# A change to a kernel

A Trainium2 kernel in raw Bass. Each change is traced through the code before it is run; then its result is given, and at the end why.

## The inputs

From the reference program:

~~~python
kernel_name = 'mk_gps_d2_gnn_r16_e8c618'
~~~

The reference program's inputs, by name, type and shape:

~~~text
x: float32 [3125, 256]
src: int32 [100000]
dst: int32 [100000]
edge_type_64: int32 [100000]
edge_weight: float32 [100000]
edge_weight_n2: float32 [100000]
L0_gnn_query_emb: float32 [256]
L0_gnn_Wq: float32 [256, 256]
L0_gnn_bq: float32 [256]
L0_gnn_Wk: float32 [256, 256]
L0_gnn_bk: float32 [256]
L0_gnn_Wv: float32 [256, 256]
L0_gnn_bv: float32 [256]
L0_gnn_rel_w: float32 [64, 64]
L0_gnn_Wo: float32 [256, 256]
L0_gnn_bo: float32 [256]
L0_gnn_gamma: float32 [256]
L0_gnn_beta: float32 [256]
L0_mix_Wq: float32 [4, 256, 256]
L0_mix_Wk: float32 [4, 256, 256]
L0_mix_Wv: float32 [4, 256, 256]
L0_mix_Wo: float32 [4, 256, 256]
L0_mix_bo: float32 [4, 256]
L0_mix_ln1_g: float32 [4, 256]
L0_mix_ln1_b: float32 [4, 256]
L0_mix_W1: float32 [4, 256, 1024]
L0_mix_b1: float32 [4, 1024]
L0_mix_W2: float32 [4, 1024, 256]
L0_mix_b2: float32 [4, 256]
L0_mix_ln2_g: float32 [4, 256]
L0_mix_ln2_b: float32 [4, 256]
L0_ffn_gate_w: float32 [256, 16]
L0_ffn_gate_b: float32 [16]
L0_ffn_w1: float32 [16, 256, 512]
L0_ffn_w2: float32 [16, 256, 512]
L0_ffn_w3: float32 [16, 512, 256]
L1_gnn_gamma: float32 [256]
L1_gnn_beta: float32 [256]
L1_gnn_W_in: float32 [256, 256]
L1_gnn_b_in: float32 [256]
L1_gnn_W_out: float32 [256, 256]
L1_gnn_b_out: float32 [256]
L1_gnn_W_x2i: float32 [512, 512]
L1_gnn_b_x2i: float32 [512]
L1_gnn_W_h2h: float32 [256, 512]
L1_mix_Wqkv: float32 [1536, 256]
L1_mix_Wout: float32 [256, 512]
L1_mix_bout: float32 [256]
L1_ffn_attention_mask: float32 [8, 1, 1, 256]
L1_ffn_wr: float32 [256, 1]
L1_ffn_br: float32 [1]
L1_ffn_w1: float32 [256, 1024]
L1_ffn_b1: float32 [1024]
L1_ffn_w2: float32 [1024, 256]
L1_ffn_b2: float32 [256]
~~~

## The kernel

This version passes the check below. Parts that the changes do not touch are left out, as marked.

~~~python
import struct
import concourse.bass as bass
from concourse import mybir
from contextlib import ExitStack
F32 = mybir.dt.float32
BF16 = mybir.dt.bfloat16
I32 = mybir.dt.int32
ALU = mybir.AluOpType
ACT = mybir.ActivationFunctionType
AX = mybir.AxisListType
ds = bass.ds
N = 3125
D = 256
P = 128
NT = -(-N // P)
TAIL = N - (NT - 1) * P
NU = 4
E = 100000
EP = P
EW = E // EP
EU = -(-E // EP)
EC = -(-EU // 8) * 8
# ... lines 23 to 25 left out
ROW = 4
UB = 8
BESIDE = (32, 154, 172, 76)
FRONTS = (tuple(range(0, NT, 2)), tuple(range(12, NT)), (5, 7, 9, 10, 11, 13, 15, 16, 17, 19, 21, 23, 24), tuple(t for t in range(4, NT) if t % 6 != 4))
BACKS = ((3, 3, 3, 3, 2), (3, 3, 3, 3, 2), (3, 3, 3, 3, 2), ())
# ... lines 31 to 40 stand in the diff
RB = 220
SR = RB // 2
MT = 8
NP = NT * P
CELLS = NP * NP
BARE = (4095 << 6) | (1 << 30)
FAR = struct.unpack("<f", struct.pack("<I", 0x7F03FFC0))[0]
# ... lines 48 to 53 stand in the diff
def need(eng, sem, value):
    if not isinstance(value, int) or value > 0:
        eng.wait_ge(sem, value)
# ... lines 57 to 65 left out
def at(t):
    return ds(t, 1)
class LinAtt:
    LH, LD = 8, 64
# ... lines 70 to 73 left out
        sb = lambda name, shape, dt=F32: k.sb(c, "l_" + name, shape, dt)
# ... lines 75 to 102 left out
    def mask(self, pool):
        LD, v = self.LD, self.heads(self.bd[:, :])
        pool.affine_select(out=v, in_=self.heads(self.k.ones[:, :]), compare_op=ALU.is_ge, fill=0.0,
                           base=0, pattern=[[-LD, P // LD], [0, LD]], channel_multiplier=1)
        pool.drain()
        pool.affine_select(out=v, in_=v, compare_op=ALU.is_ge, fill=0.0,
                           base=LD - 1, pattern=[[LD, P // LD], [0, LD]], channel_multiplier=-1).then_inc(self.s_bd, 1)
# ... lines 110 to 124 left out
    def spread(self, dve, j):
        LH, LD = self.LH, self.LD
# ... lines 127 to 254 left out
class Kernel:
# ... lines 256 to 258 left out
        self.sems, self.live = None, []
    def sb(self, ctx, name, shape, dt=F32):
        return ctx.enter_context(self.nc.sbuf_tensor(name, shape, dt))
# ... lines 262 to 269 left out
    def stage(self, build, *args):
        with ExitStack() as self.sems:
            self.live = []
            build(*args)
            with self.nc.Block() as block:
                @block.gpsimd
                def _(pool):
                    for s in self.live:
                        pool.sem_clear(s)
    def dram(self, name, shape, dt=F32):
        return self.nc.dram_tensor(name, shape, dt, kind="Internal").ap()
    def constants(self):
# ... lines 282 to 292 left out
        with scratch, nc.Block() as block:
            @block.gpsimd
            def _(pool):
# ... lines 296 to 300 left out
                pool.affine_select(out=identf[:, :], in_=identf[:, :], compare_op=ALU.not_equal, fill=1.0,
                                   base=0, pattern=[[-1, P]], channel_multiplier=1).then_inc(c_set, 1)
                pool.affine_select(out=lower[:, :], in_=ones[:, :], compare_op=ALU.is_gt, fill=0.0,
                                   base=0, pattern=[[1, P]], channel_multiplier=-1)
# ... lines 305 to 331 left out
    def open_up(self):
        nc, a, XN, RES = self.nc, self.a, self.XN, self.RES
        n = self.sem
        x_in, x_st, x_sd, x_xn, x_set, z_tail = (n(f"x_{x}") for x in ("in", "st", "sd", "xn", "set", "z"))
        s_in, s_pin, s_io, s_cp, s_ior = (n(f"q_{x}") for x in ("in", "pin", "io", "cp", "ior"))
        s_oh, s_hs, s_cnt, s_hd = (n(f"q_{x}") for x in ("oh", "hs", "cnt", "hd"))
        s_p0, s_w1, s_p1, s_bo, s_own, s_pad = (n(f"q_{x}") for x in ("p0", "w1", "p1", "bo", "own", "pad"))
        s_cf, s_ct, s_cr, s_cd, s_park, s_rec = (n(f"q_{x}") for x in ("cf", "ct", "cr", "cd", "park", "rec"))
        HC, HL, HH = 28, 64, N // 64 + 1
        NB = EC // (2 * HC)
        K, SG, SP = self.KEYS, self.SG, self.SP
        with ExitStack() as c:
            sb = lambda name, shape, dt=F32: self.sb(c, "q_" + name, shape, dt)
            X, st = sb("x", [P, NT, D]), sb("stats", [P, NT, 6])
# ... lines 346 to 355 left out
            CNT, FOLD = sb("cnt", [P, 2 * NT]), sb("fold", [P, 2, P])
# ... lines 357 to 362 left out
            with nc.Block() as block:
# ... lines 364 to 373 left out
                def _(pool):
# ... lines 375 to 380 left out
                    pool.affine_select(out=v, in_=self.ones[:, :].rearrange("p (h d) -> p h d", d=32), compare_op=ALU.is_ge, fill=0.0,
                                       base=0, pattern=[[-32, P // 32], [0, 32]], channel_multiplier=1)
                    pool.drain()
                    pool.affine_select(out=v, in_=v, compare_op=ALU.is_ge, fill=0.0,
                                       base=31, pattern=[[32, P // 32], [0, 32]], channel_multiplier=-1)
# ... lines 386 to 398 left out
                def _(dve):
# ... lines 400 to 420 left out
                    live = lambda x: x[0:EP, 0:EC]
# ... lines 422 to 464 left out
                    for j in range(2):
                        rows = slice(j * HL, j * HL + HL)
# ... lines 467 to 493 left out
                def _(act):
# ... lines 495 to 510 left out
                    for h in range(2):
# ... lines 512 to 520 left out
                        for q in range(4 * h, min(4 * h + 4, -(-EC // P))):
                            rows = min(P, EC - q * P)
# ... lines 523 to 532 left out
                def _(pe):
                    pe.wait_ge(s_cf, 1)
                    for q in range(-(-EC // P)):
                        rows = min(P, EC - q * P)
# ... lines 537 to 547 left out
                    halves = CNT[:, :].rearrange("p (t w) -> p w t", w=2)
# ... lines 549 to 577 left out
    def sort_on_dve(self, dve):
        g, halves = 0, 0
# ... lines 580 to 607 left out
        g, halves = 0, 0
# ... lines 609 to 630 left out
        g, halves = 0, 0
# ... lines 632 to 666 left out
        rows = NP // FILL
# ... lines 668 to 675 left out
        s_tr, s_tt, s_mm = (self.sem(f"p_{x}") for x in ("tr", "tt", "mm"))
        s_kv, s_vq = self.sem("p_kv"), self.sem("p_vq")
        s_out = [self.sem(f"p_out{i}") for i in range(2)]
        s_in, s_lin, s_st, s_sf, s_rt, s_half, s_re, s_th, s_tp = (self.sem(f"k_{x}") for x in ("in", "lin", "st", "sf", "rt", "half", "re", "th", "tp"))
# ... lines 680 to 844 left out
        s_set, s_rel, s_oh, s_q, s_k, s_sc, s_d, s_ex, s_va, s_vw, s_a, s_ev = (n(f"a_{x}") for x in (
            "set", "rel", "oh", "q", "k", "sc", "d", "ex", "va", "vw", "a", "ev"))
# ... lines 847 to 849 left out
        s_got, s_out = self.soft_sems("a_got", UB), self.soft_sems("a_out", AU)
# ... lines 851 to 1076 left out
    def att_nodes(self):
        nc = self.nc
        MROW, ACC, NDR = self.MROW, self.ACC, self.NDR
# ... lines 1080 to 1082 left out
        s_oh, s_sc, s_pv, s_acc = (n(f"n_{x}") for x in ("oh", "sc", "pv", "acc"))
        s_xn = n("n_xn")
        s_ld = [n(f"n_ld{i}") for i in range(2)]
        HW = HEADS * (HD + 1)
        NR, PACE, LEAD = SW // ROW, 62, 4
        with ExitStack() as c:
            sb = lambda name, shape, dt=F32: self.sb(c, "n_" + name, shape, dt)
            AR, oh = sb("AR", [P, 2, UB, HW]), sb("oh", [P, UB, P])
            MT, SCN = sb("MT", [P, HEADS, NR]), sb("SCN", [P, 2, HEADS, NR])
# ... lines 1092 to 1300 left out
    def att_out(self):
        nc, a = self.nc, self.a
        ACC, XN, RES = self.ACC, self.XN, self.RES
# ... lines 1304 to 1306 left out
        s_x, s_xr, s_in, s_row, s_tr, s_tt, s_mm, s_g, s_st, s_sd = (n(f"o_{x}") for x in ("x", "xr", "in", "row", "tr", "tt", "mm", "g", "st", "sd"))
        s_rd, s_own = n("o_rd"), n("o_own")
        s_vs = [n(f"o_vs{g}") for g in range(NT // 5)]
        with ExitStack() as c:
            sb = lambda name, shape, dt=F32: self.sb(c, "o_" + name, shape, dt)
            pb = lambda name, shape, dt=F32: self.pb(c, "o_" + name, shape, dt)
            X, VS = sb("X", [P, NT, D]), sb("VS", [P, NT, D])
            W, gamma = sb("W", [P, 2, D]), sb("gamma", [P, D])
            none, rden = sb("none", [P, NT, HEADS]), sb("rden", [P, NT, HEADS])
            row, rowT = sb("rows", [P, 2, D]), sb("rowT", [P, 2, 2, P])
# ... lines 1317 to 1320 left out
            with nc.Block() as block:
# ... lines 1322 to 1339 left out
                def _(dve):
# ... lines 1341 to 1346 left out
                    def step(i, u):
                        on, t, r = tile(i, u, 0, NU, NT)
                        if on:
# ... lines 1350 to 1353 left out
                            bare = none[:, at(t), :].squeeze(1).bitcast(I32).unsqueeze(2).to_broadcast([P, HEADS, HD])
# ... lines 1355 to 1430 left out
    def mix0(self):
# ... lines 1432 to 1442 left out
        with ExitStack() as c:
            sb = lambda name, shape, dt=F32: self.sb(c, "m_" + name, shape, dt)
            pb = lambda name, shape, dt=F32: self.pb(c, "m_" + name, shape, dt)
            Wqkv, Wo, brow, st, bd = self.Wqkv, self.Wo, self.brow, self.rst, self.bd
            g1, b1, g2, b2, bf = (self.cols[:, x:x + k] for x, k in ((0, 2), (2, 2), (4, 2), (6, 2), (8, FC)))
            mean, rstd = sb("mean", [P, NT]), sb("rstd", [P, NT])
            row, rowT = sb("rows", [P, 2, D]), sb("rowT", [P, 2, 2, P])
# ... lines 1450 to 1458 left out
            G = QK[:, 0:10, :].rearrange("p t c -> p (t c)").rearrange("p (f n) -> p f n", f=FC)
            hT = QK[:, 10:15, :].rearrange("p t c -> p (t c)")[:, 0:2 * GT * P].rearrange("p (c n) -> p c n", c=2)
            frow = QK[:, 15:18, :].rearrange("p t c -> p (t c)")[:, 0:GT * D].rearrange("p (j d) -> p j d", j=GT)
            crow, same, place = sb("crow", [EP, 2, MT, EP]), sb("same", [EP, 2, 2, MT, EP], BF16), sb("place", [EP, 2, MT])
# ... lines 1463 to 1472 left out
            for layer in range(LAYERS):
# ... lines 1474 to 1479 left out
                base = sum(len(FRONTS[x]) + sum(BACKS[x]) for x in range(layer))
# ... lines 1481 to 1487 left out
                def compare_cells(dve, m):
# ... lines 1489 to 1492 left out
                    for w in range(2):
                        other = self.CELL[:, edges(m)].rearrange("p (q w) -> p q w", w=2)[:, :, 1 - w]
# ... lines 1495 to 1518 left out
                with nc.Block() as block:
                    @block.gpsimd
                    def _(pool):
                        def place(count):
# ... lines 1523 to 1557 left out
                    FRONT, BACK = 16 * 6 * (layer + 1), 16 * 5 * (layer + 1)
                    @block.vector
                    def _(dve):
# ... lines 1561 to 1568 left out
                        def step(i, u):
# ... lines 1570 to 1577 left out
                            if on:
# ... lines 1579 to 1583 left out
                                rows = slice(0, TAIL if t == NT - 1 else P)
# ... lines 1585 to 1646 left out
                        def rows(g):
# ... lines 1648 to 1748 left out
                    def _(pe):
# ... lines 1750 to 1779 left out
                        def step(i, u):
                            on, t, r = tile(i, u, 0, NU, NT)
                            if on:
# ... lines 1783 to 1787 left out
                                rows = slice(0, TAIL if final else P)
# ... lines 1789 to 1857 left out
    def norm_rows(self, dve, mean, rstd, s_st, s_sd, s_xn):
        self.finish_stats(dve, self.rst, mean, rstd, NT).then_inc(s_st, 1)
        dve.wait_ge(s_sd, 1)
        dve.reciprocal(rstd, rstd)
        dve.drain()
        for t in range(NT):
            dve.tensor_scalar(self.XN[:, t, :], self.RES[:, t, :], mean[:, t:t + 1], rstd[:, t:t + 1], ALU.subtract, ALU.mult).then_inc(s_xn, 1)
    def root(self, act, rstd, s_st, s_sd):
        act.wait_ge(s_st, 1)
        act.activation(rstd, rstd, ACT.Sqrt, bias=self.eps[:, :]).then_inc(s_sd, 1)
    def load_expert(self, eng, t, e, part):
        r, a = t % 4, self.a
        if part:
            eng.dma_start(self.W3[:, r, :, :], a["L0_ffn_w3"][at(e), :, :].squeeze(0).rearrange("(c p) f -> p c f", p=P)).then_inc(self.s_w3[r], 16)
        else:
            eng.dma_start(self.W1[:, r, :, :], a["L0_ffn_w1"][at(e), :, :].squeeze(0).rearrange("(c p) f -> p c f", p=P)).then_inc(self.s_w[r], 16)
            eng.dma_start(self.W2[:, r, :, :], a["L0_ffn_w2"][at(e), :, :].squeeze(0).rearrange("(c p) f -> p c f", p=P)).then_inc(self.s_w[r], 16)
    def route(self, ctx, xs_tab):
        nc, a, XN = self.nc, self.a, self.XN
        n = self.sem
        self.XTILE = XTILE = self.sb(ctx, "XTILE", [1, XT], I32)
        self.IDX, self.TOKEN = (self.sb(ctx, x, [P, XT], I32) for x in ("IDX", "TOKEN"))
        self.MINE = self.sb(ctx, "MINE", [P, XT])
# ... lines 1881 to 1888 stand in the diff
            pb = lambda name, shape, dt=F32: self.pb(c, "r_" + name, shape, dt)
            gw, gb = sb("gw", [P, 2, NX]), sb("gb", [P, NX])
            rowT = sb("rowT", [P, 2, 2, P])
# ... lines 1892 to 1894 left out
            m1, m2, ix, sf = (sb(x, [P, NT]) for x in ("m1", "m2", "ix", "sf"))
            TOT, CUM = sb("TOT", [P, NX, NT]), sb("CUM", [P, NX, NT])
# ... lines 1897 to 1903 stand in the diff
            pt = [pb(f"pt{b}", [P, 2, P]) for b in range(2)]
            pl = [pb(f"pl{b}", [P, NX]) for b in range(2)]
            ppf, ptot = pb("ppf", [P, NT, NX]), pb("ptot", [P, NT, NX])
            pid = pb("pid", [P, 512])
# ... lines 1908 to 1910 left out
            with nc.Block() as block:
                @block.sync
# ... lines 1913 to 1919 stand in the diff
                        sp.wait_ge(s_xn, g * 5 + 5)
                        sp.dma_start(slots[:, part, 0:D], XN[:, part, :]).then_inc(s_park, 16)
                    regs = [sp.alloc_register(f"r_x{j}") for j in range(4)]
                    sp.wait_ge(s_xt, 1)
                    sp.load(regs, XTILE[0:1, 0:4])
                    first = [sp.snap(g, min_val=0, max_val=NX - 1) for g in regs]
                    for part in range(2):
# ... lines 1927 to 1934 stand in the diff
                    dve.memset(xt[:, :], 0.0)
# ... lines 1936 to 1942 stand in the diff
                    dve.wait_ge(s_in, 32)
                    def step(i, u):
                        on, t, r = tile(i, u, 0, NU, NT)
                        if on:
                            dve.wait_ge(s_mm, t + 1)
                            dve.tensor_tensor(LG[:, at(t), :], pl[r % 2][:, :], gb[:, :], ALU.add).then_inc(s_lg, 1)
                    steps(dve, NT, NU, 0, step)
                    dve.drain()
                    for m, oh in ((m1, OH1), (m2, OH2)):
                        dve.tensor_reduce(m[:, :], LG[:, :, :], AX.X, ALU.max)
                        dve.drain()
                        dve.tensor_tensor(TMP[:, :, :], LG[:, :, :], wide(m[:, :]), ALU.is_lt)
# ... lines 1955 to 1965 left out
                    dve.tensor_tensor(m2[:, :], m2[:, :], m1[:, :], ALU.subtract).then_inc(s_d, 1)
                    dve.tensor_tensor(OH[:, :, :], OH1[:, :, :], OH2[:, :, :], ALU.add).then_inc(s_oh, 1)
                    dve.wait_ge(s_e, 1)
# ... lines 1969 to 1993 left out
                    for e in range(1, NX):
                        dve.scalar_tensor_tensor(out=xt[:, :], in0=self.iota_t[0:1, 0:XT], scalar=tb[0:1, e:e + 1], in1=xt[:, :], op0=ALU.is_ge, op1=ALU.add)
                        dve.drain()
                    dve.tensor_copy(XTILE[:, :], xt[:, :]).then_inc(s_xt, 1)
                    dve.tensor_scalar(tb[:, :], tb[:, :], float(P), None, ALU.mult)
# ... lines 1999 to 2002 left out
                    for j, oh in enumerate((OH1, OH2)):
                        dve.tensor_tensor(FIRST[:, :, :], TMP[:, :, :], oh[:, :, :], ALU.mult)
                        dve.drain()
                        dve.tensor_reduce(SLF[:, j, :], FIRST[:, :, :], AX.X, ALU.add)
                        dve.drain()
                        last = dve.tensor_copy(META[:, :, j], SLF[:, j, :])
                    last.then_inc(s_meta, 1)
                    dve.drain()
                    dve.tensor_scalar(SLF[:, :, NT - 1], SLF[:, :, NT - 1], self.lower[:, TAIL:TAIL + 1], inside[:, :], ALU.mult, ALU.add)
                    dve.drain()
                    dve.tensor_copy(SLI[:, :, :], SLF[:, :, :])
# ... lines 2014 to 2020 left out
                    for q in range(2 * NT // CW):
                        part = slice(q * CW, q * CW + CW)
                        over = lambda x, w: flat(x)[:, part].unsqueeze(2).to_broadcast([P, CW, w])
                        dve.tensor_tensor(OT[:, part, :], self.iota_t[:, 0:XT].unsqueeze(1).to_broadcast([P, CW, XT]), over(HIGH, XT), ALU.is_equal)
                        dve.tensor_tensor(OL[:, part, :], self.iota_t[:, :].unsqueeze(1).to_broadcast([P, CW, P]), over(LOW7, P), ALU.is_equal)
# ... lines 2026 to 2035 stand in the diff
                    def step(i, u):
                        on, t, r = tile(i, u, 0, NU, NT)
                        if on:
                            act.wait_ge(s_tr, t + 1)
                            need(act, s_mm, t - 1)
                            act.activation(rowT[:, r % 2, :, :], pt[r % 2][:, :, :], ACT.Copy).then_inc(s_tt, 1)
                    steps(act, NT, NU, 0, step)
                    act.wait_ge(s_d, 1)
                    act.activation(m2[:, :], m2[:, :], ACT.Exp).then_inc(s_e, 1)
                @block.tensor
                def _(pe):
                    pe.wait_ge(s_in, 32)
                    def step(i, u):
                        on, t, r = tile(i, u, 0, NU, NT)
                        if on:
                            b = r % 2
                            pe.wait_ge(s_xn, t + 1)
                            need(pe, s_tt, t - 1)
                            pe.transpose(pt[b][:, 0, :], XN[:, t, 0:P], self.identf[:, :])
                            pe.transpose(pt[b][:, 1, :], XN[:, t, P:], self.identf[:, :]).then_inc(s_tr, 1)
                        on, t, r = tile(i, u, 1, NU, NT)
                        if on:
                            b = r % 2
                            pe.wait_ge(s_tt, t + 1)
# ... lines 2060 to 2062 left out
                            last.then_inc(s_mm, 1)
                    steps(pe, NT, NU, 1, step)
                    pe.wait_ge(s_oh, 1)
                    pe.matmul(ppf[:, :, :], self.lower[:, :], OH[:, :, :], start=True, stop=True)
                    pe.matmul(ptot[:, :, :], self.ones[:, :], OH[:, :, :], start=True, stop=True).then_inc(s_pf, 1)
                    for q in range(2 * NT // CW):
                        pe.wait_ge(s_one, q + 1)
                        for x in range(q * CW, q * CW + CW):
                            last = pe.matmul(pid[:, 0:XT], OL[:, x, :], OT[:, x, :], start=x == 0, stop=x == 2 * NT - 1)
# ... lines 2072 to 2093 stand in the diff
            pt = pb("pt", [P, 2, P])
            ph1, ph2 = [pb(f"ph1{b}", [P, HX]) for b in range(2)], [pb(f"ph2{b}", [P, HX]) for b in range(2)]
            pht = pb("pht", [P, HC, P])
            py = [pb(f"py{b}", [P, D]) for b in range(2)]
            with nc.Block() as block:
                @block.sync
                def _(sp):
                    regs = [sp.alloc_register(f"e_x{j}") for j in range(XU)]
                    ex = [None]
                    def step(i, u):
                        if u % XU == 0 and 0 < i < XT // XU:
                            sp.load(regs, XTILE[0:1, ds(i * XU, XU)])
                            ex[0] = [sp.snap(g, min_val=0, max_val=NX - 1) for g in regs]
                        on, t, r = tile(i, u, 0, XU, XT)
                        if on and t >= XU:
                            e = ex[0][r]
                            need(sp, s_h, t - 3)
                            self.load_expert(sp, t, e, 0)
                            need(sp, s_y, t - 3)
                            self.load_expert(sp, t, e, 1)
                    steps(sp, XT, XU, 0, step)
                @block.gpsimd
# ... lines 2116 to 2123 stand in the diff
                        pool.indirect_dma_start(XS[:, t % XR, :], None, xs_tab, bass.IndirectOffsetOnAxis(self.IDX[:, at(t)], 0)).then_inc(s_x[t % XR], 16)
                        if t >= BACK:
                            give(t - BACK)
# ... lines 2127 to 2133 stand in the diff
                        on, t, r = tile(i, u, 0, XU, XT)
                        if on:
                            b = r % 2
                            dve.wait_ge(s_sl, t + 1)
                            need(dve, s_htr, t - 1)
                            dve.tensor_tensor(hid[:, b, :], sl[:, b, :], ph2[b][:, :], ALU.mult).then_inc(s_hid, 1)
# ... lines 2140 to 2153 stand in the diff
                def _(act):
                    def step(i, u):
                        on, t, r = tile(i, u, 0, XU, XT)
                        if on:
                            act.wait_ge(s_tr, t + 1)
                            need(act, s_h, t - 1)
                            act.activation(xT[:, r % 2, :, :], pt[:, :, :], ACT.Copy).then_inc(s_tt, 1)
                        on, t, r = tile(i, u, 1, XU, XT)
                        if on:
                            act.wait_ge(s_h, t + 1)
                            need(act, s_hid, t - 1)
                            act.activation(sl[:, r % 2, :], ph1[r % 2][:, :], ACT.Silu).then_inc(s_sl, 1)
                        on, t, r = tile(i, u, 2, XU, XT)
                        if on:
                            act.wait_ge(s_htr, t + 1)
                            need(act, s_y, t - 1)
                            act.activation(hidT[:, r % 2, :, :], pht[:, :, :], ACT.Copy).then_inc(s_ht, 1)
                    steps(act, XT, XU, 2, step)
                @block.tensor
                def _(pe):
                    def step(i, u):
                        on, t, r = tile(i, u, 0, XU, XT)
                        if on:
                            pe.wait_ge(s_x[t % XR], 16 * (t // XR + 1))
                            need(pe, s_tt, t)
                            pe.transpose(pt[:, 0, :], XS[:, t % XR, 0:P], self.identf[:, :])
                            pe.transpose(pt[:, 1, :], XS[:, t % XR, P:D], self.identf[:, :]).then_inc(s_tr, 1)
                        on, t, r = tile(i, u, 1, XU, XT)
                        if on:
                            b = r % 2
                            pe.wait_ge(s_tt, t + 1)
                            pe.wait_ge(s_w[r], i * 32 + 32 * (1 + (u - 1) // XU))
# ... lines 2186 to 2189 left out
                            last.then_inc(s_h, 1)
                        on, t, r = tile(i, u, 2, XU, XT)
                        if on:
                            pe.wait_ge(s_hid, t + 1)
                            need(pe, s_ht, t)
                            for f in range(HC):
                                last = pe.transpose(pht[:, f, :], hid[:, r % 2, f * P:(f + 1) * P], self.identf[:, :])
                            last.then_inc(s_htr, 1)
                        on, t, r = tile(i, u, 3, XU, XT)
                        if on:
                            b = r % 2
                            pe.wait_ge(s_ht, t + 1)
                            pe.wait_ge(s_w3[r], i * 16 + 16 * (1 + (u - 3) // XU))
                            need(pe, s_ys, t - 1)
                            for f in range(HC):
# ... lines 2205 to 2216 stand in the diff
            sb = lambda name, shape, dt=F32: self.sb(c, "b_" + name, shape, dt)
            pb = lambda name, shape, dt=F32: self.pb(c, "b_" + name, shape, dt)
            room = AIN[:, :, :].rearrange("p t d -> p (t d)")
# ... lines 2220 to 2225 left out
            psum, pvar, pcol = pb("psum", [P, D]), pb("pvar", [P, D]), pb("pcol", [P, 4])
            pp = [pb(f"pp{b}", [P, 2 * D]) for b in range(4)]
            half = lambda co: slice(co * P, (co + 1) * P)
# ... lines 2229 to 2237 stand in the diff
                    for j, x in enumerate(("gamma", "beta")):
                        sp.dma_start(vec[:, j, :], a[f"L1_gnn_{x}"].partition_broadcast(P)).then_inc(s_in, 16)
                    for j, x in enumerate(("in", "out")):
# ... lines 2241 to 2246 stand in the diff
                @block.gpsimd
                def _(pool):
                    self.place_pairs(pool, EU - self.placed)
                    self.wait_pairs(pool)
                    pool.sem_inc(s_land, 1)
                    self.add_tables(pool, 0, 0, self.RES)
                @block.vector
                def _(dve):
# ... lines 2255 to 2264 stand in the diff
                    dve.wait_ge(s_in, 96)
                    dve.tensor_copy(bz[:, :, :, P - 1], bcol[:, :, :]).then_inc(s_bz, 1)
                    dve.wait_ge(s_sum, 1)
                    dve.tensor_scalar(mean[:, :], psum[:, :], 1.0 / N, None, ALU.mult)
                    dve.drain()
                    for t in range(NT):
                        dve.tensor_tensor(HB[:, t, :], XN[:, t, :], mean[:, :], ALU.subtract).then_inc(s_cen, 1)
# ... lines 2272 to 2274 left out
                    dve.wait_ge(s_sd, 1)
# ... lines 2276 to 2311 left out
                def _(pe):
# ... lines 2313 to 2318 left out
                    for t in range(NT):
                        rows = slice(0, TAIL if t == NT - 1 else P)
# ... lines 2321 to 2323 left out
                    for t in range(NT):
                        rows = slice(0, TAIL if t == NT - 1 else P)
# ... lines 2326 to 2365 left out
    def pair_sums(self, HB, AIN, AOUT):
        nc, RES, XN = self.nc, self.RES, self.XN
        n = self.sem
        s_in, s_add, s_tr, s_ev, s_om, s_ao = (n(f"w_{x}") for x in ("in", "add", "tr", "ev", "om", "ao"))
# ... lines 2370 to 2373 left out
        with ExitStack() as c:
# ... lines 2375 to 2387 left out
            with nc.Block() as block:
# ... lines 2389 to 2438 left out
                def _(pe):
                    def strip(t, j, b):
                        X = strips[b].rearrange("p (d c) -> p d c", c=2)
                        pe.wait_ge(s_sum, t * 4 + 4)
                        for v in range(32):
# ... lines 2444 to 2452 left out
                            if v < NT:
                                last = pe.matmul(pin[r][:, v % 2, :], X[:, v * P:(v + 1) * P, 0], XN[:, at(t), :].squeeze(1), start=True, stop=True)
                                if v % 2 or v == NT - 1:
                                    last.then_inc(s_in, 1)
# ... lines 2457 to 2466 left out
    def gates(self, HB, AIN, AOUT):
        nc, a, XN, RES, G = self.nc, self.a, self.XN, self.RES, self.G
        n = self.sem
        s_hb, s_ta, s_tb, s_ea, s_eb, s_mx, s_mm, s_gt, s_dn = (n(f"g_{x}") for x in ("hb", "ta", "tb", "ea", "eb", "mx", "mm", "gt", "dn"))
        CH = 5
        s_res = [n(f"g_res{i}") for i in range(NT // CH)]
        with ExitStack() as c:
# ... lines 2474 to 2478 left out
            pg = [pb(f"pg{b}", [P, 2, D]) for b in range(2)]
            pm = [pb(f"pm{b}", [P, D]) for b in range(2)]
# ... lines 2481 to 2487 stand in the diff
                    sp.dma_start(self.W2[:, :, :], a["L1_ffn_w2"].rearrange("(c p) f -> p c f", p=P)).then_inc(self.s_ffn, 16)
                    sp.dma_start(self.bf[:, :], a["L1_ffn_b1"].rearrange("(c p) -> p c", p=P)).then_inc(self.s_ffn, 16)
                    sp.dma_start(self.br[:, :], a["L1_ffn_br"].partition_broadcast(P)).then_inc(self.s_ffn, 16)
                @block.gpsimd
                def _(pool):
# ... lines 2493 to 2495 left out
                    for t in range(NT + 1):
# ... lines 2497 to 2499 left out
                        if t:
                            pool.tensor_tensor(HB[:, t - 1, 0:D - 1], HB[:, t - 1, 0:D - 1], self.TROW[:, 0:D - 1], ALU.add)
                            pool.tensor_copy(HB[:, t - 1, D - 1:], HC[:, t - 1:t]).then_inc(s_hb, 1)
                @block.vector
                def _(dve):
                    for t in range(NT + 1):
# ... lines 2506 to 2509 left out
                        if t:
                            e, b = t - 1, (t - 1) % 2
                            dve.wait_ge(s_res[e // CH], 16)
# ... lines 2513 to 2566 left out
    def last_ffn(self, w_tab, out):
        nc, a, XN, RES = self.nc, self.a, self.XN, self.RES
# ... lines 2569 to 2572 left out
        s_nst, s_nsd, s_xn = (n(f"f_{x}") for x in ("nst", "nsd", "xn"))
        s_tr, s_tt, s_u, s_gel, s_y, s_yr, s_yb, s_res, s_out = (n(f"f_{x}") for x in ("tr", "tt", "u", "gel", "y", "yr", "yb", "res", "out"))
        s_wr, s_bw, s_w, s_st, s_ld, s_gm, s_gt, s_g1, s_gb, s_cd, s_pf = (n(f"k_{x}") for x in ("wr", "bw", "w", "st", "ld", "gm", "gt", "g1", "gb", "cd", "pf"))
        W1, W2, bf, br = self.W1, self.W2, self.bf, self.br
        live = lambda t: TAIL if t == NT - 1 else P
        wide = lambda g, h: GH - (NT * P - N) if (g, h) == (NG - 1, 1) else GH
        with ExitStack() as c:
# ... lines 2580 to 2586 left out
            ROW, HIT = sb("ROW", [P, NT * P]), sb("HIT", [P, NT * P])
            G, GA, GK, gm, g1 = sb("G", [P, NT]), sb("GA", [P, NT]), sb("GK", [P, NT]), sb("gm", [P, 1]), sb("g1", [1, 1])
            gs, cand, pre, cum, left = sb("gs", [P, 1]), sb("cand", [P, NT]), sb("pre", [P, NT]), sb("cum", [P, NT]), sb("left", [P, 1])
# ... lines 2590 to 2593 left out
            with nc.Block() as block:
# ... lines 2595 to 2610 left out
                def _(pool):
                    pool.wait_ge(s_bw, 16)
                    for t in range(NT):
                        rows = slice(0, live(t))
# ... lines 2615 to 2617 left out
                def _(dve):
# ... lines 2619 to 2669 left out
                    for t in range(NT):
                        rows = slice(0, live(t))
# ... lines 2672 to 2675 left out
                def _(act):
                    self.root(act, rstd[:, :], s_nst, s_nsd)
                    def step(i, u):
# ... lines 2679 to 2685 left out
                        if on:
                            for j in range(GT):
                                act.wait_ge(s_y, gy * GT + (j + 1))
                                rows = slice(0, live(gy * GT + j))
# ... lines 2690 to 2698 left out
                def _(pe):
# ... lines 2700 to 2711 left out
                    def step(i, u):
# ... lines 2713 to 2721 left out
                        if on:
                            pe.wait_ge(s_gel, (gy + 1) * (2 * FC))
                            for j in range(GT):
# ... lines 2725 to 2729 left out
                                last.then_inc(s_y, 1)
                        on, g, _ = tile(i, u, 0, 1, NG)
                        if on:
                            pe.wait_ge(s_tt, (g + 1) * GT)
# ... lines 2734 to 2744 left out
    def run(self, out):
        a = self.a
        self.kv_tab, self.row_tab = self.dram("kv_tab", [NP, 2 * D]), self.dram("row_tab", [RB * P, HEADS * (HD + 1)])
# ... lines 2748 to 2754 stand in the diff
        table = ExitStack()
        RECS = self.sb(table, "REC", [P, NP // 4, 8], BF16)
        self.REC, self.FARC = RECS[:, 0:EC, :], self.sb(table, "FARC", [EP, EC])
# ... lines 2758 to 2761 left out
        with ExitStack() as rows:
            self.KEYS = self.sb(rows, "KEYS", [P, 2, SW])
# ... lines 2764 to 2768 left out
            with ExitStack() as cells:
# ... lines 2770 to 2776 left out
                self.stage(self.open_up)
                self.stage(self.mix0)
            with ExitStack() as att:
                self.QS = self.sb(att, "QS", [P, NT, 3, D], BF16)
                self.stage(self.project)
                with ExitStack() as best:
                    self.stage(self.att_rows, best)
# ... lines 2784 to 2793 stand in the diff
        self.s_ffn = self.soft_sems("f_in", 1)[0]
        with ExitStack() as l1:
            HB = self.sb(l1, "HB", [P, NT, D])
# ... lines 2797 to 2803 stand in the diff
        self.stage(self.last_ffn, w_tab, out)
        ffn.close()
        table.close()
def build(nc, a, out):
    k = Kernel(nc, a)
    with k.ctx, nc.allow_non_contiguous_dma(reason="small vectors, one element per partition"):
# ... lines 2810 to 2825 left out
~~~

## The check

Each version is built for the chip and then run in the instruction-level simulator with its race detector on. The run must end, and the outputs must be finite and agree with the reference within bounds. A version can fail by a data race, a semaphore race, a deadlock, NaN or inf, wrong values, a read of memory that it has not written, or a refusal by the build. The simulator fills memory that was never written with NaN and refuses most reads of bytes that still belong to an earlier tile. The race detector takes semaphore waits and drains, with what follows from them, as order. Queue order serves between TensorE's matmuls and transposes, except in the row-tile case below; on another engine it does not order a compute instruction's write after an earlier compute instruction's read, whatever the distance. It also counts as data races, when nothing orders them, two engines on one PSUM bank and 32-partition quadrant, reads included; two matmuls from different row tiles of one tiling mode into one bank and quadrant; and two Pool instructions in which different Q7 cores both read or both write the same 16 partitions, the cores being counted from each operand's start partition. A wait on an engine's compute instruction covers its earlier compute instructions. Most reads of SBUF or PSUM bytes last written under another tensor's name are refused, padding included.

## Change 1, to the kernel above

~~~diff
--- before.py
+++ after.py
@@ -31,10 +31,10 @@
 ALONE = 40
 NODES = 184
 LAST = 14
-NZ = 500
-FILL = 16
-EARLY = 6
-LATE = 4
+NZ = 640
+FILL = 25
+EARLY = 9
+LATE = 6
 TOP, LOW = SW.bit_length() - 1, P.bit_length() - 1
 SORTING = (0, 1, 2)
 SLOTS = (0, 2, 4, 6, 8, 10, 12, 14, 15)
@@ -48,6 +48,7 @@
 LEAST = -1e20
 HEADS, HD, NREL = 4, 64, 64
 NX, HX, PICK = 16, 512, 2
+XW = D + 16
 XT = (PICK * N + NX * (P - 1)) // P
 BIG = 1e30
 EPS = 1e-5
@@ -1881,8 +1882,8 @@
         self.W1, self.W2 = (self.sb(ctx, f"e_W{x}", [P, 4, 2, HX]) for x in (1, 2))
         self.W3 = self.sb(ctx, "e_W3", [P, 4, HX // P, D])
         self.s_w, self.s_w3 = self.soft_sems("e_w", 4), self.soft_sems("e_v", 4)
-        s_in, s_st, s_sd, s_xn, s_tr, s_tt, s_mm, s_lg, s_d, s_e, s_oh, s_pf, s_xt, s_one, s_id, s_io, s_park, s_meta, s_res = (n(f"r_{x}") for x in (
-            "in", "st", "sd", "xn", "tr", "tt", "mm", "lg", "d", "e", "oh", "pf", "xt", "one", "id", "io", "park", "meta", "res"))
+        s_in, s_st, s_sd, s_xn, s_tr, s_tt, s_mm, s_lg, s_d, s_e, s_oh, s_pf, s_xt, s_one, s_id, s_io, s_park, s_meta = (n(f"r_{x}") for x in (
+            "in", "st", "sd", "xn", "tr", "tt", "mm", "lg", "d", "e", "oh", "pf", "xt", "one", "id", "io", "park", "meta"))
         CW = 10
         with ExitStack() as c:
             sb = lambda name, shape, dt=F32: self.sb(c, "r_" + name, shape, dt)
@@ -1897,7 +1898,8 @@
             te, ti, tb = sb("te", [P, NX]), sb("ti", [P, NX], I32), sb("tb", [P, NX])
             xt = sb("xt", [1, XT])
             TOK, TOKF, inside = sb("tok", [P, NT], I32), sb("tokf", [P, 2, NT]), sb("inside", [P, 1])
-            DUMP, dump, MINE, META, bare = sb("DUMP", [P, 1], I32), sb("dump", [P, 1]), sb("MINE", [P, XT], I32), sb("META", [P, NT, 4]), sb("bare", [P, XT])
+            DUMP, dump, MINE, META = sb("DUMP", [P, 1], I32), sb("dump", [P, 1]), sb("MINE", [P, XT], I32), sb("META", [P, NT, 4])
+            bare, other = sb("bare", [P, XT]), sb("other", [P, XT])
             SLF, LOW7, HIGH = sb("slf", [P, 2, NT]), sb("low7", [P, 2, NT]), sb("high", [P, 2, NT])
             SLI, LOI, HII = (sb(x, [P, 2, NT], I32) for x in ("sli", "loi", "hii"))
             OL, OT = sb("OL", [P, 2 * NT, P]), sb("OT", [P, 2 * NT, XT])
@@ -1913,7 +1915,6 @@
                 def _(sp):
                     sp.dma_start(gw[:, :, :], a["L0_ffn_gate_w"].rearrange("(c p) f -> p c f", p=P)).then_inc(s_in, 16)
                     sp.dma_start(gb[:, :], a["L0_ffn_gate_b"].partition_broadcast(P)).then_inc(s_in, 16)
-                    sp.dma_start(self.res_tab[0:NP, :].rearrange("(t p) d -> p t d", p=P), self.RES[:, :, :]).then_inc(s_res, 16)
                     slots = xs_tab.rearrange("(t p) d -> p t d", p=P)
                     for g in range(NT // 5):
                         part = slice(g * 5, g * 5 + 5)
@@ -1927,8 +1928,7 @@
                         for t in range(4):
                             self.load_expert(sp, t, first[t], part)
                     sp.wait_ge(s_meta, 1)
-                    sp.dma_start(slots[:, :, D:], META[:, :, :]).then_inc(s_park, 16)
-                    sp.wait_ge(s_res, 16)
+                    sp.dma_start(slots[:, :, D:D + 4], META[:, :, :]).then_inc(s_park, 16)
                     sp.wait_ge(s_park, 16 * (NT // 5 + 1))
                 @block.vector
                 def _(dve):
@@ -1936,7 +1936,7 @@
                     dve.tensor_scalar(inside[:, :], self.lower[:, TAIL:TAIL + 1], -1.0, None, ALU.add)
                     dve.wait_ge(s_io, 3)
                     for j in range(2):
-                        dve.tensor_copy(TOKF[:, j, :], TOK[:, :])
+                        dve.tensor_scalar(TOKF[:, j, :], TOK[:, :], float(j * NP + 1), None, ALU.add)
                     dve.tensor_copy(dump[:, :], DUMP[:, :])
                     dve.tensor_copy(self.MINE[:, :], MINE[:, :])
                     self.norm_rows(dve, mean[:, :], rstd[:, :], s_st, s_sd, s_xn)
@@ -2026,10 +2026,13 @@
                         dve.drain()
                         dve.tensor_tensor(OT[:, part, :], OT[:, part, :], over(TOKF, XT), ALU.mult).then_inc(s_one, 1)
                     dve.wait_ge(s_id, 1)
-                    dve.tensor_scalar(self.IDX[:, :], pid[:, 0:XT], -1.0, 0.0, ALU.add, ALU.max)
+                    dve.tensor_scalar(other[:, :], pid[:, 0:XT], NP + 0.5, -float(NP), ALU.is_gt, ALU.mult)
                     dve.tensor_scalar(bare[:, :], pid[:, 0:XT], 0.5, dump[:, :], ALU.is_lt, ALU.mult)
                     dve.drain()
+                    dve.tensor_tensor(other[:, :], other[:, :], pid[:, 0:XT], ALU.add)
                     dve.scalar_tensor_tensor(out=self.TOKEN[:, :], in0=pid[:, 0:XT], scalar=-1.0, in1=bare[:, :], op0=ALU.add, op1=ALU.add)
+                    dve.drain()
+                    dve.tensor_scalar(self.IDX[:, :], other[:, :], -1.0, 0.0, ALU.add, ALU.max)
                 @block.scalar
                 def _(act):
                     self.root(act, rstd[:, :], s_st, s_sd)
@@ -2072,22 +2075,23 @@
                     last.then_inc(s_id, 1)
                 @block.gpsimd
                 def _(pool):
-                    pool.iota(TOK[:, :], pattern=[[P, NT]], base=1, channel_multiplier=1).then_inc(s_io, 1)
-                    pool.iota(DUMP[:, :], pattern=[[0, 1]], base=NP + 1, channel_multiplier=1).then_inc(s_io, 1)
+                    pool.iota(TOK[:, :], pattern=[[P, NT]], base=0, channel_multiplier=1).then_inc(s_io, 1)
+                    pool.iota(DUMP[:, :], pattern=[[0, 1]], base=2 * NP + 1, channel_multiplier=1).then_inc(s_io, 1)
                     pool.iota(MINE[:, :], pattern=[[P, XT]], base=0, channel_multiplier=1).then_inc(s_io, 1)
                     self.place_pairs(pool, 40)
-    def experts(self, xs_tab):
+    def experts(self, xs_tab, ys_tab):
         nc, a, XTILE = self.nc, self.a, self.XTILE
         n = self.sem
         HC = HX // P
         s_x, s_w, s_w3 = self.soft_sems("e_x", 8), self.s_w, self.s_w3
-        s_tr, s_tt, s_h, s_sl, s_hid, s_htr, s_ht, s_y, s_ys, s_gs, s_add = (n(f"e_{x}") for x in ("tr", "tt", "h", "sl", "hid", "htr", "ht", "y", "ys", "gs", "add"))
-        XU, XR, YR, BACK = 4, 8, 4, 10
+        XU, XR, YR, BACK = 4, 8, 4, 11
+        s_out = [n(f"e_out{i}") for i in range(YR)]
+        s_tr, s_tt, s_h, s_sl, s_hid, s_htr, s_ht, s_y, s_ys, s_gs = (n(f"e_{x}") for x in ("tr", "tt", "h", "sl", "hid", "htr", "ht", "y", "ys", "gs"))
         LEFT = EU - self.placed - LAST
         with ExitStack() as c:
             sb = lambda name, shape, dt=F32: self.sb(c, "e_" + name, shape, dt)
             pb = lambda name, shape, dt=F32: self.pb(c, "e_" + name, shape, dt)
-            XS, xT = sb("XS", [P, XR, D + 4]), sb("xT", [P, 2, 2, P])
+            XS, xT = sb("XS", [P, XR, XW]), sb("xT", [P, 2, 2, P])
             hit, gate = sb("hit", [P, XU, 2]), sb("gate", [P, XU])
             W1, W2, W3 = self.W1, self.W2, self.W3
             sl, hid, hidT, ys = sb("sl", [P, 2, HX]), sb("hid", [P, 2, HX]), sb("hidT", [P, 2, HC, P]), sb("ys", [P, YR, D])
@@ -2116,8 +2120,7 @@
                 def _(pool):
                     def give(t):
                         pool.wait_ge(s_ys, t + 1)
-                        need(pool, s_add, 16 * t)
-                        pool.indirect_dma_start(self.res_tab, bass.IndirectOffsetOnAxis(self.TOKEN[:, at(t)], 0), ys[:, t % YR, :], None, compute_op=ALU.add).then_inc(s_add, 16)
+                        pool.indirect_dma_start(ys_tab, bass.IndirectOffsetOnAxis(self.TOKEN[:, at(t)], 0), ys[:, t % YR, :], None).then_inc(s_out[t % YR], 16)
                     for t in range(XT):
                         need(pool, s_tr, t - XR + 1)
                         need(pool, s_gs, t - XR + 1)
@@ -2127,7 +2130,8 @@
                         self.place_pairs(pool, LEFT * (t + 1) // XT - LEFT * t // XT)
                     for t in range(XT - BACK, XT):
                         give(t)
-                    pool.wait_ge(s_add, 16 * XT)
+                    for r in range(YR):
+                        pool.wait_ge(s_out[r], 16 * len(range(r, XT, YR)))
                 @block.vector
                 def _(dve):
                     def step(i, u):
@@ -2140,14 +2144,14 @@
                             dve.wait_ge(s_x[t % XR], 16 * (t // XR + 1))
                             dve.tensor_tensor(hit[:, r, :], XS[:, t % XR, D:D + 2], self.MINE[:, at(t)].to_broadcast([P, 2]), ALU.is_equal)
                             dve.drain()
-                            dve.tensor_tensor(hit[:, r, :], hit[:, r, :], XS[:, t % XR, D + 2:], ALU.mult).then_inc(s_gs, 1)
+                            dve.tensor_tensor(hit[:, r, :], hit[:, r, :], XS[:, t % XR, D + 2:D + 4], ALU.mult).then_inc(s_gs, 1)
                             dve.drain()
                             dve.tensor_tensor(gate[:, at(r)], hit[:, r, 0:1], hit[:, r, 1:2], ALU.add)
                         on, t, r = tile(i, u, 3, XU, XT)
                         if on:
                             b = r % 2
                             dve.wait_ge(s_y, t + 1)
-                            need(dve, s_add, 16 * (t - YR + 1))
+                            need(dve, s_out[t % YR], 16 * (t // YR))
                             dve.tensor_scalar(ys[:, t % YR, :], py[b][:, :], gate[:, at(r)], None, ALU.mult).then_inc(s_ys, 1)
                     steps(dve, XT, XU, 3, step)
                 @block.scalar
@@ -2205,12 +2209,12 @@
                                 last = pe.matmul(py[b][:, :], hidT[:, b, f, :], W3[:, r, f, :], start=f == 0, stop=f == HC - 1)
                             last.then_inc(s_y, 1)
                     steps(pe, XT, XU, 3, step)
-    def batch_norm(self, HB, AIN):
+    def batch_norm(self, HB, AIN, AOUT, ys_tab):
         nc, a, XN = self.nc, self.a, self.XN
         n = self.sem
         s_w, s_in, s_st, s_rt, s_xn, s_sum, s_cen, s_sqr, s_sq, s_var, s_sd, s_row, s_col, s_q, s_p, s_pr, s_g, s_ge, s_bz = (n(f"b_{x}") for x in (
             "w", "in", "st", "rt", "xn", "sum", "cen", "sqr", "sq", "var", "sd", "row", "col", "q", "p", "pr", "g", "ge", "bz"))
-        s_land, s_res = n("b_land"), [n(f"b_res{g}") for g in range(NT // 5)]
+        s_park, s_land, s_all, s_ys = n("b_park"), n("b_land"), n("b_all"), [n(f"b_ys{g}") for g in range(NT // 5)]
         self.s_whole, self.s_part, self.s_sum = self.soft_sems("w_x", 2), self.soft_sems("w_c", 2), self.soft_sems("w_sum", 1)[0]
         G, SROW, TROW, XC = self.G, self.SROW, self.TROW, self.XC
         with ExitStack() as c:
@@ -2229,9 +2233,11 @@
             with nc.Block() as block:
                 @block.sync
                 def _(sp):
+                    halves = ys_tab[0:2 * NP, :].rearrange("(j t p) d -> p j t d", j=2, p=P)
                     for g in range(NT // 5):
                         part = slice(g * 5, g * 5 + 5)
-                        sp.dma_start(self.RES[:, part, :], self.res_tab[0:NP, :].rearrange("(t p) d -> p t d", p=P)[:, part, :]).then_inc(s_res[g], 16)
+                        for j, place in enumerate((HB, AOUT)):
+                            sp.dma_start(place[:, part, :], halves[:, j, part, :]).then_inc(s_ys[g], 16)
                     for j, x in enumerate(("in", "out")):
                         sp.dma_start(WT[:, :, j, :], a[f"L1_gnn_W_{x}T"].rearrange("(c p) f -> p c f", p=P)).then_inc(s_w, 16)
                     sp.dma_start(WX[:, :, :], a["L1_gnn_W_x2i"].rearrange("(c p) f -> p c f", p=P)).then_inc(s_w, 16)
@@ -2241,6 +2247,11 @@
                         sp.dma_start(bcol[:, j, :], a[f"L1_gnn_b_{x}"].rearrange("(c p) -> p c", p=P)).then_inc(s_in, 16)
                     sp.dma_start(WH[:, :, :], a["L1_gnn_W_h2h"].rearrange("(c p) f -> p c f", p=P)).then_inc(s_in, 16)
                     sp.dma_start(bx[:, :], a["L1_gnn_b_x2i"].partition_broadcast(1)).then_inc(s_in, 16)
+                    for g in range(NT // 5):
+                        part = slice(g * 5, g * 5 + 5)
+                        sp.wait_ge(s_all, g + 1)
+                        sp.dma_start(self.res_tab.rearrange("(t p) d -> p t d", p=P)[:, part, :], self.RES[:, part, :]).then_inc(s_park, 16)
+                    sp.wait_ge(s_park, 16 * (NT // 5))
                     sp.wait_ge(s_xn, NT)
                     sp.wait_ge(s_land, 1)
                     self.load_strip(sp, 0, self.RES)
@@ -2255,10 +2266,17 @@
                     dve.memset(bz[:, :, :, :], 0.0)
                     dve.memset(last_one[:, :], 0.0)
                     dve.memset(Q[:, :, :], 0.0)
-                    for t in range(NT):
-                        if t % 5 == 0:
-                            dve.wait_ge(s_res[t // 5], 16)
-                        dve.bn_stats(self.rst[:, t, :], self.RES[:, t, :])
+                    live = lambda t: TAIL if t == NT - 1 else P
+                    for g in range(NT // 5):
+                        dve.wait_ge(s_ys[g], 32)
+                        for place in (HB, AOUT):
+                            for t in range(g * 5, g * 5 + 5):
+                                rows = slice(0, live(t))
+                                last = dve.tensor_tensor(self.RES[rows, t, :], self.RES[rows, t, :], place[rows, t, :], ALU.add)
+                            dve.drain()
+                        last.then_inc(s_all, 1)
+                        for t in range(g * 5, g * 5 + 5):
+                            dve.bn_stats(self.rst[:, t, :], self.RES[:, t, :])
                     dve.drain()
                     self.norm_rows(dve, rmean[:, :], rstd[:, :], s_st, s_rt, s_xn)
                     dve.memset(last_one[:, P - 1:], 1.0)
@@ -2481,7 +2499,7 @@
             with nc.Block() as block:
                 @block.sync
                 def _(sp):
-                    res = self.res_tab[0:NP, :].rearrange("(t p) d -> p t d", p=P)
+                    res = self.res_tab.rearrange("(t p) d -> p t d", p=P)
                     for i in range(NT // CH):
                         sp.dma_start(RES[:, i * CH:(i + 1) * CH, :], res[:, i * CH:(i + 1) * CH, :]).then_inc(s_res[i], 16)
                     sp.dma_start(self.W1[:, :, :], a["L1_ffn_w1"].rearrange("(c p) f -> p c f", p=P)).then_inc(self.s_ffn, 16)
@@ -2748,7 +2766,7 @@
         self.ty_tab, self.dl_tab = self.dram("ty_tab", [P * SW], BF16), self.dram("dl_tab", [P * SW // ROW], BF16)
         self.pairs, self.cell_tab = [self.dram(f"pairs{h}", [CELLS + EP * EC, 2]) for h in range(2)], self.dram("cell_tab", [EC, EP])
         self.xn_tab = self.dram("xn_tab", [NP, D])
-        self.res_tab = self.dram("res_tab", [NP + P, D])
+        self.res_tab = self.dram("res_tab", [NP, D])
         self.stage(self.constants)
         self.XN = self.sb(self.ctx, "XN", [P, NT, D])
         self.RES, self.rst = self.sb(self.ctx, "RES", [P, NT, D]), self.sb(self.ctx, "rst", [P, NT, 6])
@@ -2784,10 +2802,10 @@
                     self.ACC = self.QS[:, :, :, :].rearrange("p t j d -> p (t j d)").bitcast(F32)[:, 0:NT * HEADS * (HD + 1)].rearrange("p (t d) -> p t d", t=NT)
                     self.stage(self.att_nodes)
                 self.stage(self.att_out)
-        xs_tab = self.dram("xs_tab", [NP, D + 4])
+        xs_tab, ys_tab = self.dram("xs_tab", [NP, XW]), self.dram("ys_tab", [2 * NP + P, D])
         with ExitStack() as moe:
             self.stage(self.route, moe, xs_tab)
-            self.stage(self.experts, xs_tab)
+            self.stage(self.experts, xs_tab, ys_tab)
         ffn = ExitStack()
         self.W1, self.W2 = self.sb(ffn, "f_W1", [P, 2, 1024]), self.sb(ffn, "f_W2", [P, 8, D])
         self.bf, self.br = self.sb(ffn, "f_bf", [P, 8]), self.sb(ffn, "f_br", [P, 1])
@@ -2797,7 +2815,7 @@
             AIN, AOUT = self.sb(l1, "AIN", [P, NT, D]), self.sb(l1, "AOUT", [P, NT, D])
             self.M2, self.G = self.sb(l1, "M2", [P, 2, D]), self.sb(l1, "G", [P, 6, 2 * D])
             self.SROW, self.TROW, self.XC = self.sb(l1, "SROW", [P, D]), self.sb(l1, "TROW", [P, D]), self.sb(l1, "XC", [P, NT])
-            self.stage(self.batch_norm, HB, AIN)
+            self.stage(self.batch_norm, HB, AIN, AOUT, ys_tab)
             self.stage(self.pair_sums, HB, AIN, AOUT)
             self.stage(self.gates, HB, AIN, AOUT)
         w_tab = self.dram("w_tab", [NT * P])
~~~

### Trace

1. The hunks in order.
- NZ 500→640, FILL 16→25, EARLY 6→9, LATE 4→6: the zero fill.
- XW = 272: a row width.
- `route`: s_res and the store of RES to `res_tab` leave. META goes to columns D:D+4. TOKF becomes token + j*NP + 1, DUMP starts at 2*NP+1, and the new tile `other` produces IDX.
- `experts`: XS is [P, 8, 272], s_add becomes s_out[0..3], and BACK is 11. The accumulate into `res_tab` becomes a plain scatter into `ys_tab`. The DVE wait changes to match.
- `batch_norm`: HB and AOUT are loaded from `ys_tab` (s_ys), added to RES (s_all), and RES is stored to `res_tab` (s_park).
- `gates`: the slice of `res_tab` goes.
- `run`: `res_tab` [NP, D], `xs_tab` [NP, 272], `ys_tab` [2*NP+P, D], and the new call arguments.

2. Fill constants. N=3125 gives NT=25 and NP=3200. `rows = NP // FILL` was 200 and is now 128, both exact. A piece was 200*3200*2 = 1,280,000 elements, or 10,000 per partition = 20*500. It is now 819,200, or 6,400 per partition = 10*640. Both new values divide evenly. EARLY+LATE = 15 stays below 25, as 10 stayed below 16. The lines that use them are left out.

3. Route arithmetic. For j=0 pid is token+1, in 1..3125. For j=1 it is token+3201, in 3201..6325. Does the split at 3200.5 catch token 0 of j=1? 3201 > 3200.5, so `other` = -3200 + 3201 = 1 and IDX = 0. For token 3124: 6325-3200-1 = 3124. For an empty slot pid = 0, `other` = 0, and IDX = max(-1, 0) = 0. All of these integers are exact in fp32. `other` is drained between its first write and its add, and again before IDX. Only one PSUM tensor is an input of each of these instructions. This closes.

4. TOKEN. A live slot gets pid-1, which is token or NP+token. An empty slot gets 0 - 1 + (2*NP+1+p) = 6400+p. The maximum is 6527 and `ys_tab` has 6528 rows, so no index is out of bounds. Every live (j, token) pair occurs in one slot. All empty slots on one partition share one row.

5. The gathered width. Who writes columns 260..271 of `xs_tab`? `slots[:, part, 0:D]` and `slots[:, :, D:D + 4]` stop at 260. The gather carries 12 unwritten columns into XS. The compute reads stop at 0:P, P:D, D:D+2 and D+2:D+4, so no engine uses them. The old printed code also accumulated into `res_tab` rows NP.., while its only printed store covered 0:NP. A DMA alone touching unwritten DRAM was therefore not a failure there, as far as the printed lines show. XS grows by 8*12*4 = 384 bytes and `other` takes 256.

6. `experts` ring and deadlock. XT = (6250+2032)//128 = 64. `give(t)` issues at Pool trip t+11 and increments s_out[t%4]. DVE waits for 16*(t//4): t=3 has no wait; t=4 waits for 16 on s_out[0], which is give(0) complete; t=63 waits for 240 on s_out[3], which is give(59). Reuse of `ys` is safe. The final waits are 256 each, with 16 tiles per semaphore. Can Pool block itself? At trip t it waits for transpose t-8 and gate t-8. The gate lies at a stage of at most 3, so by DVE trip t-5 the earlier output writes reach ys(t-9), which needs give(t-13), issued at trip t-2. Trip t's own give(t-11) needs ys(t-11), hence give(t-15), issued at trip t-4. No cycle forms.

7. What orders the scatters against each other? The removed line was `need(pool, s_add, 16 * t)`: give(t) issued only after every earlier one had landed. The new `give` waits only for `s_ys` at t+1. Through the DVE wait that implies give(t-4) has completed, and nothing about give(t-1), give(t-2) or give(t-3). The Trainium skill's DMA page says that two DMAs are unordered even on one queue, and that only the full completion count orders them.

8. Do scatters less than four apart write the same bytes? Live rows are unique, so those do not overlap. For the shared rows: the number of occupied tiles is the sum of ceil(count/128) over 16 experts. 6250 assignments fill 48.8 tiles, and rounding adds about half a tile per expert, so roughly 57 of 64 tiles hold anything. The last several tiles match no one-hot, so pid is 0 on all 128 partitions. Then give(62) and give(63) both write rows 6400..6527 of `ys_tab`. Full occupation of all 64 tiles would require nearly every expert to leave only a few tokens in its last tile, which drawn routing does not do.

9. Can another wait order those two? give(62) increments s_out[2] and give(63) increments s_out[3]. Pool first waits on these in the loop after all gives. The DVE write of tile 63 waits on s_out[3] at 240, which covers give(59). PE, ACT and SP do not wait on s_out in the printed lines. `place_pairs` between gives has its body left out, but the last 11 gives run in `for t in range(XT - BACK, XT): give(t)` with nothing between them. Tiles 60..63 are therefore mutually unordered: two writes to the same DRAM rows. The data is discarded, yet it is still a write-write race. A detector that counts the whole table as the extent of the scatter would report it earlier, at give(0) and give(1).

10. `batch_norm`. `halves` covers 6400 rows as 2*25*128. Each s_ys[g] receives 32 and is waited at 32. Rows 3125..3199 of each half are unwritten, but the adds use `rows` = 0:53 at t=24, so that content stays out of RES. The HB adds are drained before the AOUT adds, and those before `bn_stats`. The `then_inc` on `last` covers the earlier adds. The `res_tab` store waits for s_all = g+1, and `load_strip` into RES follows s_park = 80 and s_xn = 25. RES persists in SBUF from earlier stages. HB is rewritten only after further waits and drains. This closes.

11. `gates` reads `res_tab` over exactly NP rows, stored and waited for in the `batch_norm` stage. This closes.

12. Weighing. Index arithmetic, ring counts and the new `batch_norm` adds hold. What remains is the shared discard rows 6400+p, written by neighbouring scatters whose only chain was removed. The surplus columns and the unused table rows rank below it, since no compute instruction consumes them. The forecast is a data race on `ys_tab`, with the reservation that a detector which does not follow indirect targets would let the version through.

Verdict before the run: it fails with a data race (chance of passing: 37 in 100).

### Result

The version produced NaN or inf.

~~~text
NonfiniteError: xs_tab has 1536 nan elements, 4.411764705882353% of the runs that the gather moves
~~~

## Trying a fix

Step 5 sees the unwritten columns but calls them harmless. The message refuses the gather itself: NaN is counted in the `xs_tab` runs it moves, whether or not an engine reads them afterwards. With XW = D + 16 a row has 272 elements. `slots[:, part, 0:D]` and `slots[:, :, D:D + 4]` write 260, so 12 stay NaN: 12 * 128 rows = 1536, and 12/272 = 4.41%. The XW line set this off. A repair can fill columns 260..271 before `route` ends. Storing 12 finite XN columns there keeps the row width and needs no SBUF. The same slip stands in `batch_norm`: `halves` loads rows 3125..3199 and 6325..6399 of `ys_tab`, which no scatter writes. That load has to stop at TAIL in the last tile.

~~~diff
--- before.py
+++ after.py
@@ -1930,5 +1930,6 @@
                     sp.wait_ge(s_meta, 1)
                     sp.dma_start(slots[:, :, D:D + 4], META[:, :, :]).then_inc(s_park, 16)
-                    sp.wait_ge(s_park, 16 * (NT // 5 + 1))
+                    sp.dma_start(slots[:, :, D + 4:XW], XN[:, :, 0:XW - D - 4]).then_inc(s_park, 16)
+                    sp.wait_ge(s_park, 16 * (NT // 5 + 2))
                 @block.vector
                 def _(dve):
@@ -2236,7 +2237,9 @@
                     halves = ys_tab[0:2 * NP, :].rearrange("(j t p) d -> p j t d", j=2, p=P)
                     for g in range(NT // 5):
-                        part = slice(g * 5, g * 5 + 5)
+                        part, t = slice(g * 5, g * 5 + 4), g * 5 + 4
+                        rows = slice(0, TAIL if t == NT - 1 else P)
                         for j, place in enumerate((HB, AOUT)):
                             sp.dma_start(place[:, part, :], halves[:, j, part, :]).then_inc(s_ys[g], 16)
+                            sp.dma_start(place[rows, t, :], halves[rows, j, t, :]).then_inc(s_ys[g], 16)
                     for j, x in enumerate(("in", "out")):
                         sp.dma_start(WT[:, :, j, :], a[f"L1_gnn_W_{x}T"].rearrange("(c p) f -> p c f", p=P)).then_inc(s_w, 16)
@@ -2269,5 +2272,5 @@
                     live = lambda t: TAIL if t == NT - 1 else P
                     for g in range(NT // 5):
-                        dve.wait_ge(s_ys[g], 32)
+                        dve.wait_ge(s_ys[g], 64)
                         for place in (HB, AOUT):
                             for t in range(g * 5, g * 5 + 5):
~~~

All 272 columns of every `xs_tab` row are now written and waited for: five XN stores, META and the padding give s_park 7 * 16. XN is complete at the padding store, since the loop waited for s_xn at 25. Each s_ys[g] now gets four increments of 16, matched by the wait for 64. The main risk is a fault hidden so far: scatters of neighbouring empty tiles share rows 6400+p of `ys_tab`, as steps 7 to 9 show, and may be reported as a race. Chance of passing: 50 in 100.

The patched version failed with a data race.

~~~text
RaceCondition: Single-core race (core 0)
WRITE(ys_tab) without proper synchronization with prior op WRITE(ys_tab) that updates e_out0 to 16, but this WRITE only waited on e_out0 >= 0 since its last clear or decrement (4 increments before that are not counted). Both are SDMA packets (numbered per (queue, engine) ring, over the whole run, in the order their producers registered them): prior is packet #1655 on SWDGE queue 0 (qPoolDynamic) engine 0; current is packet #1662 on SWDGE queue 0 (qPoolDynamic) engine 0: same ring (engine 0), but no packet from #1655 up to (not including) #1662 carries DMB or WB, and a bit on the later packet i [cut]
[cut]
~~~

### A second try, on top of the first

The run shows the first fault gone: no NaN is reported and the scatters run. A race it hid now shows, the one steps 7 and 8 foresaw; the message is cut. The prior WRITE(ys_tab) takes e_out0 to 16, so it is give(0). The current one waited only for e_out0 >= 0. The DVE's wait before ys(4) would give give(4) the count 16, so it is likely one of give(1) to give(3). Packets #1655 and #1662 share a ring, but a write after a write is unordered there. The change set this off by replacing `need(pool, s_add, 16 * t)` with nothing in `give`. A repair can order each scatter after the previous one. Separate discard rows would not serve if the whole table counts as extent, so `give` waits on the previous tile's s_out.

~~~diff
--- before.py
+++ after.py
@@ -2122,4 +2122,5 @@
                     def give(t):
                         pool.wait_ge(s_ys, t + 1)
+                        need(pool, s_out[(t - 1) % YR], 16 * ((t + YR - 1) // YR))
                         pool.indirect_dma_start(ys_tab, bass.IndirectOffsetOnAxis(self.TOKEN[:, at(t)], 0), ys[:, t % YR, :], None).then_inc(s_out[t % YR], 16)
                     for t in range(XT):
~~~

The count is 0 at t=0 and is skipped, 16 on s_out[0] at t=1, 16 on s_out[3] at t=4 and 256 on s_out[2] at t=63: each time the full count of give(t-1), which itself followed give(t-2). All scatters form one chain, whatever extent is charged to them. Pool waits only for a DMA already issued, so no deadlock arises. The `ys_tab` split, the plain writes and the four semaphores stay. Risk remains in `batch_norm` and later, not reached so far as the message shows. Chance of passing: 77 in 100.

The patched version passed the check.

The run confirms both patches together (not run on a chip); the padding store and the TAIL split in `batch_norm` were not tested alone. The chain in `give` cures the race but adds more order than needed: live rows are unique, and only the discard rows 6400+p are shared. It gives up the overlap of neighbouring scatters. A separate discard row per slot, made where `bare` is computed and with more rows in `ys_tab`, is another place to mend; it would serve only if the check follows the rows that a scatter names.

## Why change 1 failed

The rule comes from the check: memory never written is NaN, and moving it by a gather counts as a read. Before the change the table row was `D + 4` wide, so the stores of `XN` and of `META` covered it.

The second fault follows another rule: two DMA writes to the same bytes need order between them, such as a wait on the first one's full completion count. The wait on `s_add` supplied it before. The printed lines never read the shared rows 6400+p, since `halves` takes `ys_tab[0:2 * NP, :]`. By the code this race would not change a result either; the chain orders writes to discarded data.

A chip would copy leftover bytes into `XS`. The printed reads stop at `D + 4`, so by the code the results would not change; not run on a chip. To those columns only the checker objects.

The trace in hindsight. Step 5 reached the exact place, counted columns 260..271 and then closed it wrongly. It argued that "A DMA alone touching unwritten DRAM was therefore not a failure there", inferring this from the old accumulate into `res_tab` rows beyond `NP`. A scatter-accumulate does not show how the check treats a gather's source.

Step 10 likewise called the loads of rows 3125..3199 of both halves closed because the adds stop at `TAIL`. They are the same kind of read, a DMA that moves unwritten rows. No run reached them unpatched; the patched version loads only the live rows there. Step 12 then ranked the surplus columns below the race "since no compute instruction consumes them", which is the wrong test: the gather itself is the read.

Steps 7 to 9 named the second fault, unordered scatters onto shared rows. The first run stopped before it and the second reported a race on `ys_tab`, already with give(0) as the earlier write. Step 9 had put a detector's early report down to whole-table extent, but partly filled tiles also send their empty slots to rows 6400+p. The printed messages alone do not decide between these two readings. The patched version chains every scatter, so it passes under either.

To carry over. When a row of a DRAM table is widened, list the column ranges that the stores write and compare them with the full width that a gather moves. Under this check the columns need a writer even if no engine reads them. When a chain of waits between scatters is removed, look for rows that they share, discard rows included.
